# A change to a kernel

A Trainium2 kernel in raw Bass. Each change is traced through the code before it is run; then its result is given, and at the end why.

## The inputs

From the reference program:

~~~python
kernel_name = 'mk_xattn_ffn_d2_seqx_r8_94c3e8'
~~~

The reference program's inputs, by name, type and shape:

~~~text
x: float32 [2, 512, 128]
ctx_1024: float32 [2, 77, 128]
fside_Bx16_0: float32 [2, 16]
L0_xattn_ln1_w: float32 [128]
L0_xattn_ln1_b: float32 [128]
L0_xattn_ln2_w: float32 [128]
L0_xattn_ln2_b: float32 [128]
L0_xattn_Wq: float32 [128, 1024]
L0_xattn_Wkv: float32 [128, 2048]
L0_xattn_Wout: float32 [1024, 128]
L0_ffn_Ws: float32 [128, 8]
L0_ffn_bs: float32 [8]
L0_ffn_W1: float32 [8, 128, 512]
L0_ffn_b1: float32 [8, 512]
L0_ffn_W2: float32 [8, 512, 128]
L0_ffn_b2: float32 [8, 128]
L1_xattn_Wq: float32 [128, 128]
L1_xattn_bq: float32 [128]
L1_xattn_Wk: float32 [128, 128]
L1_xattn_bk: float32 [128]
L1_xattn_Wv: float32 [128, 128]
L1_xattn_bv: float32 [128]
L1_ffn_router_weight: float32 [32, 128]
L1_ffn_router_bias: float32 [32]
L1_ffn_gate_w: float32 [32, 64, 128]
L1_ffn_up_w: float32 [32, 64, 128]
L1_ffn_down_w: float32 [32, 128, 64]
L1_ffn_shared_gate_w: float32 [128, 128]
L1_ffn_shared_up_w: float32 [128, 128]
L1_ffn_shared_down_w: float32 [128, 128]
~~~

## The kernel

This version passes the check below. Parts that the changes do not touch are left out, as marked.

~~~python
from contextlib import ExitStack
import concourse.bass as bass
from concourse import mybir
ALU = mybir.AluOpType
ACT = mybir.ActivationFunctionType
X = mybir.AxisListType.X
F32 = mybir.dt.float32
BF16 = mybir.dt.bfloat16
I32 = mybir.dt.int32
F32R = mybir.dt.float32r
P = 128
B = 2
T = 8
TB = T // B
N = T * P
J = 77
BJ = B * J
H, DH = 16, 64
PAIRS = H // 2
JM, JR = 64, J - 64
RG = 8 * JR
NC = PAIRS + 2
HB = [6, 6, 4]
E0, F0 = 8, 512
FC = F0 // P
CAP = N // E0
SEARCH = 10
NM = 7
E1, I1 = 32, 64
NG, GE = 4, 8
CH = E1 * I1 // P
CHS = CH + 1
LEAD = 6
NHU, NHW = LEAD + 2, 3
EPS = 1e-5
def block_kernel(nc, x, ctx, ctx_t, cols, f_pair, f_head, row, w_kv, wq_t, w_out, w1, w2, b2, l1w, gate, up, down,
                 out):
    es = ExitStack()
    with es:
        def sb(name, shape, dt=F32):
            return es.enter_context(nc.sbuf_tensor(name, shape, dt))
        def sem(name):
            return es.enter_context(nc.semaphore(name))
        ps = es.enter_context(nc.psum_tensor("ps", [P, 8, 512], F32))
        def bank(b, a=0, n=512, p=P):
            return ps[0:p, b, a:a + n]
        def bank16(b):
            return ps[:, b, :].bitcast(BF16)
        xs = sb("xs", [P, T, P])
        z = sb("z", [P, T, P])
        zT = sb("zT", [P, N])
# ... lines 52 to 54 left out
        rstd = sb("rstd", [P, T])
# ... lines 56 to 58 left out
        ones16 = sb("ones16", [P, P], BF16)
        ones_row = sb("ones_row", [1, P])
# ... lines 61 to 66 left out
        earlier = sb("earlier", [P, NG, NG])
# ... lines 68 to 71 left out
        fp = sb("fp", [2, 2 * PAIRS])
# ... lines 73 to 79 left out
        l1q, l1kT, l1vT, rwT = lw[:, 0:P], lw[:, P:2 * P], lw[:, 2 * P:3 * P], lw[:, 3 * P:3 * P + E1]
        rwS = lw[:, 3 * P + E1:3 * P + E1 + E0]
# ... lines 82 to 84 left out
        def part_of(at, size, pattern, dt=F32, **dims):
            return region[:, at:at + size].bitcast(dt).rearrange(pattern, **dims)
# ... lines 87 to 91 left out
        scl = sb("scl", [P, PAIRS, B])
# ... lines 93 to 118 left out
        S = part_of(0, T * E0 * P // 2, "p (t e s) -> p t e s", BF16, t=T, e=E0)
        ST = part_of(T * E0 * P // 2, T * E0 * P // 2, "p (t e s) -> p t e s", BF16, t=T, e=E0)
# ... lines 121 to 128 left out
        c1 = sb("c1", [1, BJ])
        M1 = sb("M1", [P, BJ])
# ... lines 131 to 134 left out
        sc = sb("sc", [P, B, TB, E1])
# ... lines 136 to 148 left out
        W = TB * P
        first = ExitStack()
        with first:
            gs = first.enter_context(nc.sbuf_tensor("gs", [P, CHS * P], F32))
            us = first.enter_context(nc.sbuf_tensor("us", [P, CHS * P], F32))
            vmain = gs[:, 0:PAIRS * B * P].rearrange("p (c b k) -> p c b k", c=PAIRS, b=B)
            vrem = us[:, 0:2 * B * 5 * RG].rearrange("p (q b k) -> p q b k", q=2, b=B)
            M = first.enter_context(nc.sbuf_tensor("M", [P, B, H, J], F32))
            U = first.enter_context(nc.sbuf_tensor("U", [P, B, NC, P], F32))
            kT = first.enter_context(nc.sbuf_tensor("kT", [P, PAIRS, B, J], F32))
            wo = first.enter_context(nc.sbuf_tensor("wo", [P, PAIRS, P], F32))
            M_hi = first.enter_context(nc.sbuf_tensor("M_hi", [P, B, H, J], F32R))
            M_lo = first.enter_context(nc.sbuf_tensor("M_lo", [P, B, H, J], F32R))
            zq_hi = first.enter_context(nc.sbuf_tensor("zq_hi", [P, N], F32R))
            zq_lo = first.enter_context(nc.sbuf_tensor("zq_lo", [P, N], F32R))
# ... lines 164 to 167 left out
        z_hi = sb("z_hi", [P, N], F32R)
        z_lo = sb("z_lo", [P, N], F32R)
        w1s = sb("w1s", [P, E0, F0])
        w2s = sb("w2s", [P, E0, FC, P])
        hu = part_of(0, NHU * W, "p (s q) -> p s q", s=NHU)
        hw = part_of(NHU * W, NHW * W, "p (s q) -> p s q", s=NHW)
        sg = part_of((NHU + NHW) * W, 2 * W, "p (s q) -> p s q", s=2)
        yT = region[:, (NHU + NHW + 2) * W:(NHU + NHW + 3) * W]
        UB = [7, 3, 4, 6]
        ld = {k: sem("ld_" + k) for k in ("x", "ctx", "ctx_t", "cols", "fp", "fh", "row", "wk", "wv", "wq", "wo",
                                          "l1w", "w1", "w2", "b2", "gate", "up", "down")}
        pool_step = sem("pool_step")
        consts_ready = sem("consts_ready")
        moe_consts_ready = sem("moe_consts_ready")
        dve_step = sem("dve_step")
        act_step = sem("act_step")
        ctx_stats = sem("ctx_stats")
        ctx_rstd = sem("ctx_rstd")
        ln_stats = sem("ln_stats")
        ln_rstd = sem("ln_rstd")
        z_ready = sem("z_ready")
        fexp_done = sem("fexp_done")
        zc_ready = sem("zc_ready")
        zcT_done = sem("zcT_done")
        scl_ready = sem("scl_ready")
        xnT_ready = sem("xnT_ready")
        k_done = sem("k_done")
# ... lines 195 to 201 left out
        ks_read = sem("ks_read")
# ... lines 203 to 205 left out
        zT_ready = sem("zT_ready")
# ... lines 207 to 227 left out
        lg_done = sem("lg_done")
# ... lines 229 to 242 left out
        pv_sum = sem("pv_sum")
# ... lines 244 to 255 left out
        zhi_ready = sem("zhi_ready")
# ... lines 257 to 266 left out
        sig_ready = sem("sig_ready")
# ... lines 268 to 283 left out
        def _(sp):
            sp.dma_start(c_nat[:], ctx.rearrange("b j d -> j b d")).then_inc(ld["ctx"], 16)
            sp.dma_start(cl[:], cols).then_inc(ld["cols"], 16)
            sp.dma_start(wqT[:], wq_t.rearrange("(c p) d -> p c d", p=P)).then_inc(ld["wq"], 16)
            sp.dma_start(wv[:], w_kv[:, H * DH:2 * H * DH]).then_inc(ld["wv"], 16)
            sp.dma_start(fh[:], f_head).then_inc(ld["fh"], 16)
            sp.dma_start(wo[:], w_out.rearrange("(c p) d -> p c d", p=P)).then_inc(ld["wo"], 16)
            sp.dma_start(rw[:], row.broadcast_to([P, E0 + P + E1])).then_inc(ld["row"], 16)
            sp.wait_ge(crp_ready, 1)
            for part in range(3):
                sp.dma_start(crow[part:part + 1, :, :, :], crp[:, part, :, :]).then_inc(crow_ready, 16)
            sp.dma_start(cT[:], ctx_t).then_inc(ld["ctx_t"], 16)
            sp.dma_start(lw[:], l1w).then_inc(ld["l1w"], 16)
            sp.dma_start(b2s[:].rearrange("p e d -> p (e d)"), b2.broadcast_to([P, E0 * P])).then_inc(ld["b2"], 16)
            sp.wait_ge(u_done, 5)
            sp.dma_start(gs[:], gate).then_inc(ld["gate"], 16)
            sp.dma_start(us[:], up).then_inc(ld["up"], 16)
            sp.dma_start(dn[:], down).then_inc(ld["down"], 16)
            sp.wait_ge(s_done, 2 * T)
            sp.wait_ge(pv_done, T)
            sp.dma_start(w1s[:], w1.rearrange("p (e f) -> p e f", e=E0)).then_inc(ld["w1"], 16)
            sp.dma_start(w2s[:], w2.rearrange("p (e c d) -> p e c d", e=E0, c=FC)).then_inc(ld["w2"], 16)
            for b in range(B):
                sp.wait_ge(yo_ready, b + 1)
                sp.dma_start(out[b].rearrange("(t p) d -> p t d", p=P), xs[:, TB * b:TB * b + TB, :])\
                  .then_inc(stored, 16)
            sp.wait_ge(stored, 16 * B)
        @block.gpsimd
        def _(pool):
            steps = [0]
            def link(ins):
                steps[0] += 1
                ins.then_inc(pool_step, 1)
                pool.wait_ge(pool_step, steps[0])
# ... lines 318 to 327 left out
            g.memset(ones_row[:], 1.0)
            g.memset(ones16[:], 1.0).then_inc(consts_ready, 1)
            pool.wait_ge(ctx_stats, 1)
            link(g.tensor_scalar(rstdc[:], mvc[:, :, 1], EPS, None, ALU.add))
# ... lines 332 to 334 left out
            def ln(a, b, count):
                pool.wait_ge(ln_stats, count)
                link(g.tensor_scalar(veps[:, a:b], mv[:, a:b, 1], EPS, None, ALU.add))
                return g.tensor_tensor(rstd[:, a:b], veps[:, a:b], neghalf[:, a:b], ALU.pow)
            pool.wait_ge(ln_stats, 1)
            link(g.tensor_scalar(veps[:], mv[:, :, 1], 1.0 + EPS, EPS * EPS, ALU.mult, ALU.add))
            g.tensor_tensor(rstd[:], veps[:], neghalf[:], ALU.pow).then_inc(ln_rstd, 1)
            pool.wait_ge(ks_read, 1)
            for part in range(2):
                link(g.tensor_copy(crp[:, part], cr[:, part]))
# ... lines 345 to 358 left out
            def low_parts(b):
                pool.wait_ge(mhi_ready, b + 1)
                g.tensor_tensor(M_lo[:, b], M[:, b], M_hi[:, b].bitcast(F32), ALU.subtract).then_inc(mlo_ready, 1)
                pool.wait_ge(zqhi_ready, b + 1)
                r = slice(512 * b, 512 * b + 512)
                g.tensor_tensor(zq_lo[:, r], zT[:, r], zq_hi[:, r].bitcast(F32), ALU.subtract).then_inc(zqlo_ready, 1)
            low_parts(0)
            for i in range(T):
# ... lines 367 to 378 left out
                if i == T - 2:
                    ln(0, TB, 2).then_inc(ln_rstd, 1)
            ln(TB, T, 3).then_inc(ln_rstd, 1)
            pool.wait_ge(z_ready, 2 * T)
            for part in range(2):
# ... lines 384 to 398 left out
            for part in range(3):
                e = esel[part * E1:(part + 1) * E1, :]
                link(g.affine_select(out=e, in_=e, compare_op=ALU.is_ge, fill=0.0, base=0,
                                     pattern=[[1, CH * P]], channel_multiplier=-I1))
# ... lines 403 to 405 left out
            for k in range(2):
                for b in range(B):
                    ln(TB * b, TB * b + TB, 4 + 2 * k + b).then_inc(ln_rstd, 1)
            for b in range(B):
                pool.wait_ge(zhi_ready, b + 1)
                r = slice(512 * b, 512 * b + 512)
                g.tensor_tensor(z_lo[:, r], zT[:, r], z_hi[:, r].bitcast(F32), ALU.subtract).then_inc(zlo_ready, 1)
        @block.scalar
        def _(act):
            a = nc.scalar
            act.dma_start(wk[:], w_kv[:, 0:H * DH]).then_inc(ld["wk"], 16)
            act.dma_start(xs[:], x).then_inc(ld["x"], 16)
            act.dma_start(fp[:], f_pair).then_inc(ld["fp"], 16)
            act.wait_ge(consts_ready, 1)
            a.activation(ident16[:], ident[:], ACT.Copy).then_inc(ident16_ready, 1)
            for k in range(3):
                act.wait_ge(m_done, 2 * k + 1)
                nh = min(3, 8 - 3 * k)
                for b in range(B):
                    src = bank(3 + k, 0, nh * BJ).rearrange("p (h b j) -> p h b j", h=nh, b=B)
                    ins = a.activation(M[:, b, 6 * k:6 * k + 2 * nh:2, :], src[:, :, b, :], ACT.Copy)
                ins.then_inc(m_even, 1)
            act.wait_ge(ld["cols"], 16)
            for half in range(2):
                act.wait_ge(zT_done, half + 1)
                a.activation(zT[:, 512 * half:512 * half + 512], bank(7 if half == 0 else 2), ACT.Identity,
                             bias=cl[:, 3:4], scale=cl[:, 2:3]).then_inc(zT_ready, 1)
            def high_parts(b):
                if b == 0:
                    act.wait_ge(m_even, 3)
                    act.wait_ge(m_odd, 3)
                    act.wait_ge(zT_ready, 2)
                a.activation(M_hi[:, b], M[:, b], ACT.Copy).then_inc(mhi_ready, 1)
                a.activation(zq_hi[:, 512 * b:512 * b + 512], zT[:, 512 * b:512 * b + 512], ACT.Copy)\
                 .then_inc(zqhi_ready, 1)
            high_parts(0)
            act.wait_ge(vzero, 1)
            for k in range(4):
                act.wait_ge(vrem_ready, k + 1)
                for h2 in range(2):
                    r = slice(DH * h2, DH * h2 + DH)
# ... lines 447 to 449 left out
            def u_copy(k):
                b, half = divmod(k, 2)
                act.wait_ge(u_done, k + 1)
                a.activation(U[:, b, 4 * half:4 * half + 4, :],
                             bank(UB[k]).rearrange("p (c d) -> p c d", c=4), ACT.Copy).then_inc(u_main, 1)
            def exps(i):
                s = i % 2
                act.wait_ge(sub_done, 2 * i + 1)
                a.activation(pe_[:, s, 0:12, :], pe_[:, s, 0:12, :], ACT.Exp).then_inc(exp_done, 1)
                act.wait_ge(sub_done, 2 * i + 2)
                a.activation(pe_[:, s, 12:16, :], pe_[:, s, 12:16, :], ACT.Exp).then_inc(exp_done, 1)
            def evac(i):
                s = i % 2
                if i >= 2:
                    act.wait_ge(pv_done, i - 1)
                for k in range(3):
                    act.wait_ge(t_done, 3 * i + k + 1)
                    if k < 2:
                        a.activation(pT[:, s, 4 * k:4 * k + 4, :], bank(3 + k).rearrange("p (c q) -> p c q", c=4),
                                     ACT.Copy).then_inc(pT_ready, 1)
                    else:
                        a.activation(pT[0:RG, s, 8:10, :],
                                     bank(5, 0, 256, RG).rearrange("p (c q) -> p c q", c=2),
                                     ACT.Copy).then_inc(pT_ready, 1)
            def zcopy(half, k):
                act.wait_ge(zT_done, 2 * k + half + 1)
                a.activation(zT[:, 512 * half:512 * half + 512], bank(half), ACT.Copy).then_inc(zT_ready, 1)
            u_copy(0)
            exps(0)
# ... lines 479 to 488 left out
            zcopy(1, 1)
            act.wait_ge(lgs_ready, 1)
            a.activation(lg[:], lg[:], ACT.Exp).then_inc(lge_ready, 1)
            for t in range(T):
                act.wait_ge(st_done, t + 1)
                a.activation(ST[:, t].rearrange("p e s -> p (e s)"), bank16(3 + t % 2), ACT.Copy)\
                 .then_inc(ST_ready, 1)
            act.wait_ge(gather_done, 1)
            for half in range(2):
                a.activation(xin[:, 4 * half:4 * half + 4, :], bank(half).rearrange("p (e s) -> p e s", e=4),
                             ACT.Copy).then_inc(xin_ready, 1)
            for e in range(E0):
                act.wait_ge(h_done, e + 1)
                if e >= 2:
                    act.wait_ge(y_done, e - 1)
                for f in range(FC):
                    ins = a.activation(hg[:, e % 2, f, :], bank(5 + e % 2, P * f, P), ACT.Gelu_apprx_tanh,
# ... lines 506 to 509 left out
            for b in range(B):
                act.wait_ge(p1s_ready, b + 1)
                a.activation(p1[:, b], p1[:, b], ACT.Exp).then_inc(p1_ready, 1)
            for b in range(B):
                act.wait_ge(p1T_done, b + 1)
                a.activation(p1T[:, b], bank(3 + 3 * b, 0, TB * P, J), ACT.Copy).then_inc(p1T_ready, 1)
            for b in range(B):
                zcopy(b, 3)
                a.activation(z_hi[:, 512 * b:512 * b + 512], bank(b), ACT.Copy).then_inc(zhi_ready, 1)
            for b in range(B):
                act.wait_ge(rl_done, b + 1)
                a.activation(sc[:, b], bank(7, TB * E1 * b, TB * E1).rearrange("p (t e) -> p t e", t=TB), ACT.Sigmoid)\
                 .then_inc(sig_ready, 1)
            def weights_copy(b):
                act.wait_ge(wt_done, b + 1)
                a.activation(wT[:, 512 * b:512 * b + 512], bank16(7)[0:3 * E1, 512:1024], ACT.Copy)\
                 .then_inc(wT_ready, 1)
            for n in range(B * CHS):
                if n in (LEAD, CHS):
                    weights_copy(int(n == CHS))
                act.wait_ge(g_done, n + 1)
                if n >= 2:
                    act.wait_ge(hu_ready, n - 1)
                a.activation(sg[:, n % 2, :], bank(n % 2), ACT.Silu).then_inc(sg_ready, 1)
        @block.tensor
        def _(pe):
            mm = nc.tensor.matmul
            tr = nc.tensor.transpose
            pe.wait_ge(consts_ready, 1)
            pe.wait_ge(ld["fp"], 16)
            mm(bank(7, 0, 16), pair_sel[:], fp[:], start=True, stop=True).then_inc(fexp_done, 1)
            pe.wait_ge(zc_ready, 1)
            pe.wait_ge(scl_ready, 1)
            for b in range(B):
                ins = tr(bank(7, 64 + J * b, J), zc[:, b, :], ident[0:J, 0:J])
            ins.then_inc(zcT_done, 1)
            pe.wait_ge(xnT_ready, 1)
            pe.wait_ge(ld["wk"], 16)
            for k in range(3):
                for c in range(3 * k, min(3 * k + 3, PAIRS)):
                    ins = mm(bank(k, BJ * (c - 3 * k), BJ), wk[:, P * c:P * c + P], xnT[:], start=True, stop=True)
                ins.then_inc(k_done, 1)
            pe.wait_ge(wks_ready, 1)
            mm(bank(7, 0, BJ, H), wks[:], xnT[:], start=True, stop=True).then_inc(ks_done, 1)
            def trans_half(half, b, count):
                pe.wait_ge(z_ready, count)
                for t in range(4):
                    ins = tr(bank(b, P * t, P), z[:, 4 * half + t, :], ident[:])
                ins.then_inc(zT_done, 1)
            pe.wait_ge(ld["wq"], 16)
            for k in range(3):
                pe.wait_ge(kT_ready, k + 1)
                for h2 in range(2):
                    r = slice(DH * h2, DH * h2 + DH)
                    for c in range(3 * k, min(3 * k + 3, PAIRS)):
                        ins = mm(bank(3 + k if h2 == 0 else [6, 0, 1][k], BJ * (c - 3 * k), BJ), wqT[r, c, :],
                                 kT[r, c].rearrange("p b j -> p (b j)"), start=True, stop=True)
                    ins.then_inc(m_done, 1)
                if k == 1:
                    pe.wait_ge(ks_read, 1)
                    trans_half(0, 7, 4)
            trans_half(1, 2, 8)
            pe.wait_ge(ld["wv"], 16)
            for k in range(4):
                if k < 3:
                    pe.wait_ge(m_even, k + 1)
                else:
                    pe.wait_ge(m_odd, 1)
                for c in range(2 * k, 2 * k + 2):
                    ins = mm(bank(3 + k, BJ * (c - 2 * k), BJ), wv[:, P * c:P * c + P], xnT[:], start=True, stop=True)
                ins.then_inc(v_done, 1)
            def u_mains():
                pe.wait_ge(ld["wo"], 16)
                pe.wait_ge(vmain_ready, 4)
                pe.wait_ge(vrem_ready, 4)
                for k in range(4):
                    b, half = divmod(k, 2)
                    for c in range(4):
                        p = 4 * half + c
                        ins = mm(bank(UB[k], P * c, P), vmain[:, p, b, :], wo[:, p, :], start=True, stop=True)
                    ins.then_inc(u_done, 1)
            def u_rems():
                for b in range(B):
                    for q in range(2):
                        for c in range(4):
                            ins = mm(bank(5, P * (2 * b + q), P, RG), vrem[:, q, b, RG * c:RG * c + RG],
                                     wo[:, 4 * q + c, :], start=(c == 0), stop=(c == 3))
                ins.then_inc(u_done, 1)
            def scores(i):
                b = i // TB
                if i == 0:
                    pe.wait_ge(m_even, 3)
                    pe.wait_ge(m_odd, 3)
                    pe.wait_ge(zT_ready, 2)
                    pe.wait_ge(crow_ready, 16 * 3)
                if i == 2 or i == TB:
# ... lines 606 to 624 left out
            def turn(i):
                s = i % 2
                pe.wait_ge(nrm_done, i + 1)
                if i == 0:
                    pe.wait_ge(u_main, 4)
                    pe.wait_ge(u_rem, 1)
                else:
                    pe.wait_ge(pT_ready, 3 * i)
                for k in range(3):
                    for c in range(4 * k, min(4 * k + 4, NC)):
                        if c < PAIRS:
                            ins = tr(bank(3 + k, P * (c % 4), P), pn[:, s, P * c:P * c + P], ident[:])
                        else:
                            q = c - PAIRS
                            ins = tr(bank(5, P * q, P, RG), pn[:, s, H * JM + RG * q:H * JM + RG * q + RG], ident[:])
                    ins.then_inc(t_done, 1)
            def attend(i):
                s, b = i % 2, i // TB
                if i >= 2:
                    pe.wait_ge(x1_ready, i - 1)
                for c in range(NC):
                    if c % 4 == 0:
                        pe.wait_ge(pT_ready, 3 * i + c // 4 + 1)
                    r = P if c < PAIRS else RG
                    ins = mm(bank(6 + s, 0, P), pT[0:r, s, c, :], U[0:r, b, c, :], start=(c == 0), stop=(c == NC - 1))
                ins.then_inc(pv_done, 1)
# ... lines 651 to 653 left out
            u_rems()
            for i in range(2, T + 2):
                if i < T:
                    scores(i)
                if i == T + 1:
                    pe.wait_ge(sub_done, 2 * T)
                    trans_half(0, 0, T + 4)
                turn(i - 2)
                attend(i - 2)
            pe.wait_ge(ld["l1w"], 16)
            pe.wait_ge(ld["ctx_t"], 16)
            mm(bank(3, 0, BJ), l1kT, cT[:], start=True, stop=True).then_inc(l1k_done, 1)
            for b in range(B):
                ins = mm(bank(4, P * b, P, J), cT[:, J * b:J * b + J], l1vT, start=True, stop=True)
            ins.then_inc(l1v_done, 1)
            pe.wait_ge(l1k_ready, 1)
            mm(bank(5, 0, BJ), l1q, k1T[:], start=True, stop=True)
            mm(bank(5, 256, BJ, 1), cl[:, 4:5], k1T[:], start=True, stop=True).then_inc(l1m_done, 1)
            trans_half(1, 1, T + 8)
            pe.wait_ge(zT_ready, 4)
            for t in range(T):
                ins = mm(bank(2, E0 * t, E0), zT[:, P * t:P * t + P], rwS, start=True, stop=True)
            ins.then_inc(lg_done, 1)
            for k in range(SEARCH):
                pe.wait_ge(cmp_ready, k + 1)
                for t in range(T):
                    ins = mm(bank(7, 0, NM * E0), ones16[:], cmp[:, :, t, :], start=(t == 0), stop=(t == T - 1))
                ins.then_inc(cnt_done, 1)
            pe.wait_ge(ge_ready, 1)
            rank = bank(6, 0, 2 * T * E0).rearrange("p (g t e) -> p g t e", g=2, t=T)
            mm(rank, tri16[:], ge[:], start=True, stop=False, skip_group_check=True)
            for k in range(T - 1):
                for w in range(2):
                    mm(rank[:, w, k + 1:T, :], ones16[:],
                       ge[:, w, k, :].unsqueeze(1).broadcast_to([P, T - 1 - k, E0]),
                       start=False, stop=(k == T - 2), skip_group_check=True)
            for t in range(T):
                ins = mm(bank(7, 64, E0), ones16[:], ge[:, 0, t, :], start=(t == 0), stop=(t == T - 1))
            ins.then_inc(rank_done, 1)
            pe.wait_ge(zp_ready, 1)
            pe.wait_ge(prp_ready, 1)
            pe.wait_ge(ident16_ready, 1)
            for t in range(T):
                pe.wait_ge(S_ready, t + 1)
                for half in range(2):
                    for part in range(3):
                        ins = mm(bank(half), zp[:, part, t, :],
                                 S[:, t, 4 * half:4 * half + 4, :].rearrange("p e s -> p (e s)"),
                                 start=(t == 0 and part == 0), stop=(t == T - 1 and part == 2))
                for e in range(E0):
                    ins = mm(bank(2, 3 * e, 3), S[:, t, e, :], prp[:, t, e, :], start=(t == 0 and e == 0),
                             stop=(t == T - 1), skip_group_check=True)
                if t == T - 1:
                    ins.then_inc(gather_done, 1)
# ... lines 708 to 712 left out
            def expert_h(e):
                if e == 0:
                    pe.wait_ge(ld["w1"], 16)
                pe.wait_ge(xin_ready, e // 4 + 1)
                if e >= 2:
                    pe.wait_ge(hg_ready, e - 1)
                for f in range(FC):
                    ins = mm(bank(5 + e % 2, P * f, P), w1s[:, e, P * f:P * f + P], xin[:, e, :], start=True, stop=True)
                ins.then_inc(h_done, 1)
            def expert_y(e):
                if e == 0:
                    pe.wait_ge(ld["w2"], 16)
                pe.wait_ge(hg_ready, e + 1)
                if e >= 1:
                    pe.wait_ge(yp_ready, e)
                for f in range(FC):
                    ins = mm(bank(7, 128, P), hg[:, e % 2, f, :], w2s[:, e, f, :], start=(f == 0), stop=(f == FC - 1))
                ins.then_inc(y_done, 1)
            def scatter(e):
                pe.wait_ge(yp_ready, e + 1)
                if e == 0:
                    pe.wait_ge(ST_ready, T)
                for t in range(T):
                    for part in range(3):
                        ins = mm(bank(3 + t // 4, P * (t % 4), P), ST[:, t, e, :], yp[:, e % 2, part, :],
                                 start=(e == 0 and part == 0 and t % 4 == 0), stop=(e == E0 - 1),
                                 skip_group_check=True)
                    if t % 4 == 3:
                        ins.then_inc(sc_done, 1)
            expert_h(0)
            for e in range(E0):
                if e + 1 < E0:
                    expert_h(e + 1)
                expert_y(e)
                if e > 0:
                    scatter(e - 1)
            scatter(E0 - 1)
            pe.wait_ge(l1m_ready, 1)
            pe.wait_ge(l1v_ready, 1)
            pe.wait_ge(x2_ready, 1)
            for b in range(B):
                trans_half(b, b, 2 * T + 4 * b + 4)
            for b in range(B):
                pe.wait_ge(zT_ready, 5 + b)
                for t in range(TB):
                    mm(bank(2 + 2 * b, J * t, J), zT[:, P * (TB * b + t):P * (TB * b + t) + P], M1[:, J * b:J * b + J],
                       start=True, stop=False)
                    ins = mm(bank(2 + 2 * b, J * t, J), ones_row[:], c1[:, J * b:J * b + J], start=False, stop=True)
                ins.then_inc(s1_done, 1)
            for b in range(B):
                pe.wait_ge(p1_ready, b + 1)
                for t in range(TB):
                    ins = tr(bank(3 + 3 * b, P * t, P, J), p1[:, b, t, :], ident[:])
                ins.then_inc(p1T_done, 1)
            for b in range(B):
                pe.wait_ge(p1T_ready, b + 1)
                for t in range(TB):
                    ins = mm(bank(5 + 2 * b, P * t, P), p1T[:, b, P * t:P * t + P], v1[:, b, :], start=True, stop=True)
                ins.then_inc(pv1_done, 1)
            for b in range(B):
                trans_half(b, b, 3 * T + 4 * b + 4)
            pe.wait_ge(zT_ready, 8)
            pe.wait_ge(gate_split, 2)
            pe.wait_ge(ld["down"], 16)
            pe.wait_ge(esel_ready, 3)
            for b in range(B):
                if b == 1:
                    pe.wait_ge(sig_ready, 1)
                for t in range(TB):
                    q = TB * b + t
                    ins = mm(bank(7, E1 * q, E1), zT[:, P * q:P * q + P], rwT, start=True, stop=True)
                ins.then_inc(rl_done, 1)
            pe.wait_ge(sig_ready, 2)
            def weights(b):
                pe.wait_ge(wp_ready, b + 1)
                for t in range(TB):
                    ins = tr(bank16(7)[0:3 * E1, 512 + P * t:512 + P * t + P],
                             wp[:, t].rearrange("p a e -> p (a e)"), ident16[:])
                ins.then_inc(wt_done, 1)
            def by_parts(to, hi, lo, c, b):
                w, r = slice(P * c, P * c + P), slice(512 * b, 512 * b + 512)
                mm(to, hi[:, w], z_hi[:, r], start=True, stop=False)
                mm(to, hi[:, w], z_lo[:, r], start=False, stop=False)
                return mm(to, lo[:, w], z_hi[:, r], start=False, stop=True)
            def gate_up(n):
                b, c = divmod(n, CHS)
                if c == 0:
                    pe.wait_ge(zhi_ready, b + 1)
                    pe.wait_ge(zlo_ready, b + 1)
                if n >= 2:
                    pe.wait_ge(sg_ready, n - 1)
                by_parts(bank(n % 2), gate_hi, gate_lo, c, b).then_inc(g_done, 1)
                if n >= 2:
                    pe.wait_ge(hu_ready, n - 1)
                by_parts(bank(2 + n % 2), up_hi, up_lo, c, b).then_inc(u1_done, 1)
            def spread(n):
                b, c = divmod(n, CHS)
                if c == CH:
                    return
                m = CH * b + c
                if m >= 2:
                    pe.wait_ge(hw_ready, m - 1)
                pe.wait_ge(wT_ready, b + 1)
                mm(bank(4 + m % 2), esel[:, P * c:P * c + P], wT[:, 512 * b:512 * b + 512], start=True, stop=True)\
                    .then_inc(wb_done, 1)
            def down_mm(n):
                b, c = divmod(n, CHS)
                if c < CH:
                    pe.wait_ge(hw_ready, CH * b + c + 1)
                    rhs = hw[:, (CH * b + c) % NHW, :]
                else:
                    pe.wait_ge(hu_ready, n + 1)
                    rhs = hu[:, n % NHU, :]
                if c == 0 and b == 1:
                    pe.wait_ge(yT_ready, 1)
                mm(bank(6), dn[:, P * c:P * c + P], rhs, start=(c == 0), stop=(c == CH)).then_inc(dn_done, 1)
            def turn_back(b):
                pe.wait_ge(yT_ready, b + 1)
                pe.wait_ge(wT_ready, 2)
                for t in range(TB):
                    ins = tr(bank(7, P * t, P), yT[:, P * t:P * t + P], ident[:])
                ins.then_inc(yt_done, 1)
# ... lines 835 to 849 left out
        def _(dve):
            v = nc.vector
            steps = [0]
            def link(ins):
                steps[0] += 1
                ins.then_inc(dve_step, 1)
                dve.wait_ge(dve_step, steps[0])
            def stats(t0, t1):
                for t in range(t0, t1):
                    ins = v.bn_stats(st[:, t, :], xs[:, t, :])
                link(ins)
                for t in range(t0, t1):
                    ins = v.bn_aggr(mv[:, t, :], st[:, t, :])
                return ins
            def norm(t0, t1, r):
                for t in range(t0, t1):
                    v.tensor_scalar(z[:, t, :], xs[:, t, :], mv[:, t, 0:1], r[:, t:t + 1], ALU.subtract, ALU.mult)\
                     .then_inc(z_ready, 1)
            dve.wait_ge(ld["ctx"], 16)
# ... lines 869 to 871 left out
            for b in range(B):
                ins = v.bn_aggr(mvc[:, b, :], stc[:, b, :])
            ins.then_inc(ctx_stats, 1)
            dve.wait_ge(ctx_rstd, 1)
            dve.wait_ge(ctx_stats, 1)
            for b in range(B):
                ins = v.tensor_scalar(zc[:, b, :], c_nat[:, b, :], mvc[:, b, 0:1], rstdc[:, b:b + 1], ALU.subtract,
                                      ALU.mult)
            ins.then_inc(zc_ready, 1)
            dve.wait_ge(ld["x"], 16)
            stats(0, T).then_inc(ln_stats, 1)
            dve.wait_ge(fexp_done, 1)
            v.tensor_scalar(scl[:], bank(7, 0, 16).rearrange("p (c b) -> p c b", b=B), 1.0, DH ** -0.5, ALU.add,
                            ALU.mult).then_inc(scl_ready, 1)
            dve.wait_ge(ld["cols"], 16)
            dve.wait_ge(zcT_done, 1)
            v.tensor_scalar(xnT[:], bank(7, 64, BJ), cl[:, 0:1], cl[:, 1:2], ALU.mult, ALU.add).then_inc(xnT_ready, 1)
            dve.wait_ge(ld["wk"], 16)
            v.tensor_reduce(wks[:], wk[:].rearrange("p (h d) -> p h d", h=H), X, ALU.add).then_inc(wks_ready, 1)
            dve.wait_ge(scl_ready, 1)
            for k in range(3):
                dve.wait_ge(k_done, k + 1)
                c0, c1_ = 3 * k, min(3 * k + 3, PAIRS)
                v.tensor_tensor(kT[:, c0:c1_], bank(k, 0, BJ * (c1_ - c0)).rearrange("p (c b j) -> p c b j", b=B, j=J),
                                scl[:, c0:c1_, :].unsqueeze(3).broadcast_to([P, c1_ - c0, B, J]), ALU.mult)\
                 .then_inc(kT_ready, 1)
                if k == 1:
                    dve.wait_ge(ln_rstd, 1)
                    norm(0, TB, rstd)
            dve.wait_ge(ks_done, 1)
            dve.wait_ge(ld["fh"], 16)
            for b in range(B):
                ins = v.tensor_scalar(cr[:, 0, b, :], bank(7, J * b, J, H), fh[:, b:b + 1], DH ** -0.5, ALU.mult,
                                      ALU.mult)
            ins.then_inc(ks_read, 1)
            norm(TB, T, rstd)
            for k in range(3):
                dve.wait_ge(m_done, 2 * k + 2)
                nh = min(3, 8 - 3 * k)
                for b in range(B):
                    src = bank([6, 0, 1][k], 0, nh * BJ).rearrange("p (h b j) -> p h b j", h=nh, b=B)
                    ins = v.tensor_copy(M[:, b, 6 * k + 1:6 * k + 2 * nh:2, :], src[:, :, b, :])
                ins.then_inc(m_odd, 1)
            dve.wait_ge(vzero, 1)
            for k in range(4):
                dve.wait_ge(v_done, k + 1)
                for h2 in range(2):
                    r = slice(DH * h2, DH * h2 + DH)
                    src = ps[r, 3 + k, 0:2 * BJ].rearrange("p (c b j) -> p c b j", c=2, b=B)
                    for c in range(2):
                        pp = (2 * k + c) % 4
                        at = RG * pp + 2 * JR * pp + JR * h2
                        ins = v.tensor_copy(vrem[r, k // 2, :, at:at + JR], src[:, c, :, JM:J])
                ins.then_inc(vrem_ready, 1)
            SG = [(0, 12), (12, 16)]
            def sbank(g):
                if g == 0:
                    return ps[:, 0:2, 0:6 * J].rearrange("p k (h j) -> p k h j", j=J)
                return ps[:, 2:3, 0:4 * J].rearrange("p k (h j) -> p k h j", j=J)
            def submax(i):
                s = i % 2
                for g, (a, b) in enumerate(SG):
                    dve.wait_ge(s_done, 2 * i + g + 1)
                    k = 2 - g
                    link(v.tensor_reduce(mx1[:, s, a:b].rearrange("p (k h) -> p k h", k=k), sbank(g), X, ALU.max))
                    if i >= 2:
                        dve.wait_ge(nrm_done, i - 1)
                    h = (b - a) // k
                    v.tensor_tensor(pe_[:, s, a:b, :].rearrange("p (k h) j -> p k h j", k=k), sbank(g),
                                    mx1[:, s, a:b].rearrange("p (k h) -> p k h", k=k).unsqueeze(3)
                                    .broadcast_to([P, k, h, J]), ALU.subtract).then_inc(sub_done, 1)
            def sums(i):
                s = i % 2
                dve.wait_ge(exp_done, 2 * i + 2)
                link(v.tensor_reduce(sm1[:, s, :], pe_[:, s], X, ALU.add))
                v.reciprocal(rc1[:, s, :], sm1[:, s, :]).then_inc(rc_ready, 1)
            def resid(i):
                dve.wait_ge(pv_done, i + 1)
                v.tensor_tensor(xs[:, i, :], xs[:, i, :], bank(6 + i % 2, 0, P), ALU.add).then_inc(x1_ready, 1)
                if i > 0:
                    dve.wait_ge(x1_ready, i)
                    ins = v.bn_stats(st[:, i - 1, :], xs[:, i - 1, :])
                    if i == TB:
                        link(ins)
            def aggregate(t0, t1):
                for t in range(t0, t1):
                    ins = v.bn_aggr(mv[:, t, :], st[:, t, :])
                ins.then_inc(ln_stats, 1)
            for i in range(T + 3):
                if 1 <= i <= T:
# ... lines 962 to 972 left out
                if i == T:
                    dve.wait_ge(ln_rstd, 2)
                    dve.wait_ge(ln_stats, 2)
                    norm(0, TB, rstd)
            dve.wait_ge(x1_ready, T)
# ... lines 978 to 983 left out
            v.tensor_tensor(v1[:], bank(4, 0, 2 * P, J).rearrange("p (b d) -> p b d", b=B),
                            bv_b[0:J].unsqueeze(1).broadcast_to([J, B, P]), ALU.add).then_inc(l1v_ready, 1)
            dve.wait_ge(l1m_done, 1)
            v.tensor_copy(c1[:], bank(5, 256, BJ, 1))
            v.tensor_copy(M1[:], bank(5, 0, BJ)).then_inc(l1m_ready, 1)
            dve.wait_ge(ln_rstd, 3)
            norm(TB, T, rstd)
            dve.wait_ge(moe_consts_ready, 1)
# ... lines 992 to 994 left out
            link(v.memset(best[:], 0.0))
            dve.wait_ge(lg_done, 1)
            bt = lambda a: a.unsqueeze(2).broadcast_to([P, T, E0])
            link(v.tensor_tensor(lg[:], bank(2, 0, T * E0).rearrange("p (t e) -> p t e", t=T),
# ... lines 999 to 1003 left out
            link(v.reciprocal(sm8[:, 2, :], sm8[:, 1, :]))
            v.tensor_tensor(pr[:], lg[:], bt(sm8[:, 2, :]), ALU.mult).then_inc(pr_ready, 1)
            dve.wait_ge(pr_ready, 1)
            for k in range(SEARCH):
# ... lines 1008 to 1037 left out
            v.tensor_reduce(pv[:], bank(2, 0, 3 * E0).rearrange("p (e a) -> p e a", a=3), X, ALU.add)\
             .then_inc(pv_sum, 1)
            dve.wait_ge(pv_sum, 1)
            dve.wait_ge(ld["b2"], 16)
            for e in range(E0):
# ... lines 1043 to 1052 left out
            for b in range(B):
                dve.wait_ge(sc_done, 2 * (E0 - 1) + b + 1)
                link(v.tensor_tensor(xs[:, TB * b:TB * b + TB, :], xs[:, TB * b:TB * b + TB, :],
                                     bank(3 + b).rearrange("p (t d) -> p t d", t=TB), ALU.add))
                stats(TB * b, TB * b + TB).then_inc(ln_stats, 1)
            v.memset(sm4[:], 0.0).then_inc(x2_ready, 1)
            for b in range(B):
                dve.wait_ge(ln_rstd, 4 + b)
                norm(TB * b, TB * b + TB, rstd)
            dve.wait_ge(x2_ready, 1)
# ... lines 1063 to 1072 left out
            for b in range(B):
# ... lines 1074 to 1080 left out
                dve.wait_ge(x3_ready, b + 1)
                stats(TB * b, TB * b + TB).then_inc(ln_stats, 1)
            for b in range(B):
                dve.wait_ge(ln_rstd, 6 + b)
                norm(TB * b, TB * b + TB, rstd)
            by_group = sf[:].rearrange("p t (g k) -> p (t g) k", g=NG)
            def route_groups(b):
                dve.wait_ge(sig_ready, b + 1)
                link(v.tensor_tensor(sf[:], sc[:, b], rb_b.unsqueeze(1).broadcast_to([P, TB, E1]), ALU.add))
                hi4 = a4[:, 0].rearrange("p t g k -> p (t g) k")
# ... lines 1091 to 1104 left out
            def route_mask(b):
                mine = a1[:, 0].unsqueeze(3).broadcast_to([P, TB, NG, NG])
                other = a1[:, 0].unsqueeze(2).broadcast_to([P, TB, NG, NG])
                v.tensor_tensor(gg[:, 0], other, mine, ALU.is_gt)
                link(v.tensor_tensor(gg[:, 1], other, mine, ALU.is_equal))
                link(v.tensor_tensor(gg[:, 1], gg[:, 1], earlier[:].unsqueeze(1).broadcast_to([P, TB, NG, NG]),
                                     ALU.mult))
                link(v.tensor_tensor(gg[:, 0], gg[:, 0], gg[:, 1], ALU.add))
                link(v.tensor_reduce(gm[:, 0], gg[:, 0], X, ALU.add))
                link(v.tensor_scalar(gm[:, 1], gm[:, 0], 2.0, None, ALU.is_lt))
                link(v.tensor_tensor(by_group, by_group, gm[:, 1].rearrange("p t g -> p (t g)").unsqueeze(2)
                                     .broadcast_to([P, TB * NG, GE]), ALU.mult))
# ... lines 1117 to 1144 left out
            def mul_up(n):
                dve.wait_ge(sg_ready, n + 1)
                dve.wait_ge(u1_done, n + 1)
                if n >= NHU and (n - NHU) % CHS == CH:
                    dve.wait_ge(dn_done, n - NHU + 1)
                v.tensor_tensor(hu[:, n % NHU, :], sg[:, n % 2, :], bank(2 + n % 2), ALU.mult).then_inc(hu_ready, 1)
            def mul_w(n):
                b, c = divmod(n, CHS)
                if c == CH:
                    return
                m = CH * b + c
                dve.wait_ge(hu_ready, n + 1)
                dve.wait_ge(wb_done, m + 1)
                if m >= NHW:
                    dve.wait_ge(dn_done, n - NHW + 1)
                v.tensor_tensor(hw[:, m % NHW, :], hu[:, n % NHU, :], bank(4 + m % 2), ALU.mult).then_inc(hw_ready, 1)
            def add_out(b):
                dve.wait_ge(yt_done, b + 1)
                v.tensor_tensor(xs[:, TB * b:TB * b + TB, :], xs[:, TB * b:TB * b + TB, :],
                                bank(7).rearrange("p (t d) -> p t d", t=TB), ALU.add).then_inc(yo_ready, 1)
            ROUTE = [route_groups, route_mask, route_top, route_weights]
# ... lines 1166 to 1183 left out
def kernel(**inputs):
# ... lines 1185 to 1215 left out
    for name, a in per.items():
        a = np.ascontiguousarray(a)
        arrays[f"in_{name}_dram"] = a
        args.append(nc.dram_tensor(f"in_{name}_dram", a.shape, mb.dt.from_np(a.dtype), kind="ExternalInput").ap())
    args.append(nc.dram_tensor("out_0_dram", (B, TB * P, P), F32, kind="ExternalOutput").ap())
# ... lines 1221 to 1224 left out
~~~

## The check

Each version is built for the chip and then run in the instruction-level simulator with its race detector on. The run must end, and the outputs must be finite and agree with the reference within bounds. A version can fail by a data race, a semaphore race, a deadlock, NaN or inf, wrong values, a read of memory that it has not written, or a refusal by the build. The simulator fills memory that was never written with NaN and refuses most reads of bytes that still belong to an earlier tile.

## Change 1, to the kernel above

~~~diff
--- before.py
+++ after.py
@@ -174,6 +174,7 @@
         sg = part_of((NHU + NHW) * W, 2 * W, "p (s q) -> p s q", s=2)
         yT = region[:, (NHU + NHW + 2) * W:(NHU + NHW + 3) * W]
         UB = [7, 3, 4, 6]
+        WARM = [12, 4, 8, 4, 12, 8, 18, 8, 3, 18]
         ld = {k: sem("ld_" + k) for k in ("x", "ctx", "ctx_t", "cols", "fp", "fh", "row", "wk", "wv", "wq", "wo",
                                           "l1w", "w1", "w2", "b2", "gate", "up", "down")}
         pool_step = sem("pool_step")
@@ -414,8 +415,8 @@
         def _(act):
             a = nc.scalar
             act.dma_start(wk[:], w_kv[:, 0:H * DH]).then_inc(ld["wk"], 16)
+            act.dma_start(fp[:], f_pair).then_inc(ld["fp"], 16)
             act.dma_start(xs[:], x).then_inc(ld["x"], 16)
-            act.dma_start(fp[:], f_pair).then_inc(ld["fp"], 16)
             act.wait_ge(consts_ready, 1)
             a.activation(ident16[:], ident[:], ACT.Copy).then_inc(ident16_ready, 1)
             for k in range(3):
@@ -518,7 +519,7 @@
                 a.activation(z_hi[:, 512 * b:512 * b + 512], bank(b), ACT.Copy).then_inc(zhi_ready, 1)
             for b in range(B):
                 act.wait_ge(rl_done, b + 1)
-                a.activation(sc[:, b], bank(7, TB * E1 * b, TB * E1).rearrange("p (t e) -> p t e", t=TB), ACT.Sigmoid)\
+                a.activation(sc[:, b], bank(7 - 2 * b, 0, TB * E1).rearrange("p (t e) -> p t e", t=TB), ACT.Sigmoid)\
                  .then_inc(sig_ready, 1)
             def weights_copy(b):
                 act.wait_ge(wt_done, b + 1)
@@ -535,11 +536,14 @@
         def _(pe):
             mm = nc.tensor.matmul
             tr = nc.tensor.transpose
+            def keep_clock(n, b):
+                for _ in range(n):
+                    mm(bank(b), ones16[:], ones16[:].unsqueeze(1).broadcast_to([P, 4, P]), start=True, stop=True)
             pe.wait_ge(consts_ready, 1)
+            keep_clock(WARM[0], 6)
             pe.wait_ge(ld["fp"], 16)
             mm(bank(7, 0, 16), pair_sel[:], fp[:], start=True, stop=True).then_inc(fexp_done, 1)
             pe.wait_ge(zc_ready, 1)
-            pe.wait_ge(scl_ready, 1)
             for b in range(B):
                 ins = tr(bank(7, 64 + J * b, J), zc[:, b, :], ident[0:J, 0:J])
             ins.then_inc(zcT_done, 1)
@@ -550,6 +554,7 @@
                     ins = mm(bank(k, BJ * (c - 3 * k), BJ), wk[:, P * c:P * c + P], xnT[:], start=True, stop=True)
                 ins.then_inc(k_done, 1)
             pe.wait_ge(wks_ready, 1)
+            pe.wait_ge(scl_ready, 1)
             mm(bank(7, 0, BJ, H), wks[:], xnT[:], start=True, stop=True).then_inc(ks_done, 1)
             def trans_half(half, b, count):
                 pe.wait_ge(z_ready, count)
@@ -565,10 +570,6 @@
                         ins = mm(bank(3 + k if h2 == 0 else [6, 0, 1][k], BJ * (c - 3 * k), BJ), wqT[r, c, :],
                                  kT[r, c].rearrange("p b j -> p (b j)"), start=True, stop=True)
                     ins.then_inc(m_done, 1)
-                if k == 1:
-                    pe.wait_ge(ks_read, 1)
-                    trans_half(0, 7, 4)
-            trans_half(1, 2, 8)
             pe.wait_ge(ld["wv"], 16)
             for k in range(4):
                 if k < 3:
@@ -578,6 +579,9 @@
                 for c in range(2 * k, 2 * k + 2):
                     ins = mm(bank(3 + k, BJ * (c - 2 * k), BJ), wv[:, P * c:P * c + P], xnT[:], start=True, stop=True)
                 ins.then_inc(v_done, 1)
+            pe.wait_ge(ks_read, 1)
+            trans_half(0, 7, 4)
+            trans_half(1, 2, 8)
             def u_mains():
                 pe.wait_ge(ld["wo"], 16)
                 pe.wait_ge(vmain_ready, 4)
@@ -660,7 +664,13 @@
                     trans_half(0, 0, T + 4)
                 turn(i - 2)
                 attend(i - 2)
+            def logits(half):
+                pe.wait_ge(zT_ready, 3 + half)
+                for t in range(TB * half, TB * half + TB):
+                    ins = mm(bank(2, E0 * t, E0), zT[:, P * t:P * t + P], rwS, start=True, stop=True)
+                return ins
             pe.wait_ge(ld["l1w"], 16)
+            logits(0)
             pe.wait_ge(ld["ctx_t"], 16)
             mm(bank(3, 0, BJ), l1kT, cT[:], start=True, stop=True).then_inc(l1k_done, 1)
             for b in range(B):
@@ -670,15 +680,15 @@
             mm(bank(5, 0, BJ), l1q, k1T[:], start=True, stop=True)
             mm(bank(5, 256, BJ, 1), cl[:, 4:5], k1T[:], start=True, stop=True).then_inc(l1m_done, 1)
             trans_half(1, 1, T + 8)
-            pe.wait_ge(zT_ready, 4)
-            for t in range(T):
-                ins = mm(bank(2, E0 * t, E0), zT[:, P * t:P * t + P], rwS, start=True, stop=True)
-            ins.then_inc(lg_done, 1)
+            keep_clock(WARM[1], 6)
+            logits(1).then_inc(lg_done, 1)
+            keep_clock(WARM[2], 6)
             for k in range(SEARCH):
                 pe.wait_ge(cmp_ready, k + 1)
                 for t in range(T):
                     ins = mm(bank(7, 0, NM * E0), ones16[:], cmp[:, :, t, :], start=(t == 0), stop=(t == T - 1))
                 ins.then_inc(cnt_done, 1)
+                keep_clock(WARM[3], 6)
             pe.wait_ge(ge_ready, 1)
             rank = bank(6, 0, 2 * T * E0).rearrange("p (g t e) -> p g t e", g=2, t=T)
             mm(rank, tri16[:], ge[:], start=True, stop=False, skip_group_check=True)
@@ -690,6 +700,7 @@
             for t in range(T):
                 ins = mm(bank(7, 64, E0), ones16[:], ge[:, 0, t, :], start=(t == 0), stop=(t == T - 1))
             ins.then_inc(rank_done, 1)
+            keep_clock(WARM[4], 3)
             pe.wait_ge(zp_ready, 1)
             pe.wait_ge(prp_ready, 1)
             pe.wait_ge(ident16_ready, 1)
@@ -739,6 +750,7 @@
                                  skip_group_check=True)
                     if t % 4 == 3:
                         ins.then_inc(sc_done, 1)
+            keep_clock(WARM[5], 5)
             expert_h(0)
             for e in range(E0):
                 if e + 1 < E0:
@@ -749,26 +761,33 @@
             scatter(E0 - 1)
             pe.wait_ge(l1m_ready, 1)
             pe.wait_ge(l1v_ready, 1)
+            pe.wait_ge(pv_sum, 1)
+            keep_clock(WARM[6], 7)
             pe.wait_ge(x2_ready, 1)
             for b in range(B):
                 trans_half(b, b, 2 * T + 4 * b + 4)
+                mm(bank(2 + 2 * b, 0, TB * J).rearrange("p (t j) -> p t j", t=TB), ones_row[:],
+                   c1[:, J * b:J * b + J].unsqueeze(1).broadcast_to([1, TB, J]), start=True, stop=False,
+                   skip_group_check=True)
             for b in range(B):
                 pe.wait_ge(zT_ready, 5 + b)
                 for t in range(TB):
-                    mm(bank(2 + 2 * b, J * t, J), zT[:, P * (TB * b + t):P * (TB * b + t) + P], M1[:, J * b:J * b + J],
-                       start=True, stop=False)
-                    ins = mm(bank(2 + 2 * b, J * t, J), ones_row[:], c1[:, J * b:J * b + J], start=False, stop=True)
+                    ins = mm(bank(2 + 2 * b, J * t, J), zT[:, P * (TB * b + t):P * (TB * b + t) + P],
+                             M1[:, J * b:J * b + J], start=False, stop=(t == TB - 1), skip_group_check=True)
                 ins.then_inc(s1_done, 1)
+            keep_clock(WARM[7], 7)
             for b in range(B):
                 pe.wait_ge(p1_ready, b + 1)
                 for t in range(TB):
                     ins = tr(bank(3 + 3 * b, P * t, P, J), p1[:, b, t, :], ident[:])
                 ins.then_inc(p1T_done, 1)
+            keep_clock(WARM[8], 7)
             for b in range(B):
                 pe.wait_ge(p1T_ready, b + 1)
                 for t in range(TB):
                     ins = mm(bank(5 + 2 * b, P * t, P), p1T[:, b, P * t:P * t + P], v1[:, b, :], start=True, stop=True)
                 ins.then_inc(pv1_done, 1)
+            keep_clock(WARM[9], 2)
             for b in range(B):
                 trans_half(b, b, 3 * T + 4 * b + 4)
             pe.wait_ge(zT_ready, 8)
@@ -776,14 +795,12 @@
             pe.wait_ge(ld["down"], 16)
             pe.wait_ge(esel_ready, 3)
             for b in range(B):
-                if b == 1:
-                    pe.wait_ge(sig_ready, 1)
                 for t in range(TB):
                     q = TB * b + t
-                    ins = mm(bank(7, E1 * q, E1), zT[:, P * q:P * q + P], rwT, start=True, stop=True)
+                    ins = mm(bank(7 - 2 * b, E1 * t, E1), zT[:, P * q:P * q + P], rwT, start=True, stop=True)
                 ins.then_inc(rl_done, 1)
-            pe.wait_ge(sig_ready, 2)
             def weights(b):
+                pe.wait_ge(sig_ready, 2)
                 pe.wait_ge(wp_ready, b + 1)
                 for t in range(TB):
                     ins = tr(bank16(7)[0:3 * E1, 512 + P * t:512 + P * t + P],
@@ -878,16 +895,14 @@
                 ins = v.tensor_scalar(zc[:, b, :], c_nat[:, b, :], mvc[:, b, 0:1], rstdc[:, b:b + 1], ALU.subtract,
                                       ALU.mult)
             ins.then_inc(zc_ready, 1)
-            dve.wait_ge(ld["x"], 16)
-            stats(0, T).then_inc(ln_stats, 1)
-            dve.wait_ge(fexp_done, 1)
-            v.tensor_scalar(scl[:], bank(7, 0, 16).rearrange("p (c b) -> p c b", b=B), 1.0, DH ** -0.5, ALU.add,
-                            ALU.mult).then_inc(scl_ready, 1)
             dve.wait_ge(ld["cols"], 16)
             dve.wait_ge(zcT_done, 1)
             v.tensor_scalar(xnT[:], bank(7, 64, BJ), cl[:, 0:1], cl[:, 1:2], ALU.mult, ALU.add).then_inc(xnT_ready, 1)
             dve.wait_ge(ld["wk"], 16)
             v.tensor_reduce(wks[:], wk[:].rearrange("p (h d) -> p h d", h=H), X, ALU.add).then_inc(wks_ready, 1)
+            dve.wait_ge(fexp_done, 1)
+            v.tensor_scalar(scl[:], bank(7, 0, 16).rearrange("p (c b) -> p c b", b=B), 1.0, DH ** -0.5, ALU.add,
+                            ALU.mult).then_inc(scl_ready, 1)
             dve.wait_ge(scl_ready, 1)
             for k in range(3):
                 dve.wait_ge(k_done, k + 1)
@@ -895,16 +910,14 @@
                 v.tensor_tensor(kT[:, c0:c1_], bank(k, 0, BJ * (c1_ - c0)).rearrange("p (c b j) -> p c b j", b=B, j=J),
                                 scl[:, c0:c1_, :].unsqueeze(3).broadcast_to([P, c1_ - c0, B, J]), ALU.mult)\
                  .then_inc(kT_ready, 1)
-                if k == 1:
-                    dve.wait_ge(ln_rstd, 1)
-                    norm(0, TB, rstd)
             dve.wait_ge(ks_done, 1)
             dve.wait_ge(ld["fh"], 16)
             for b in range(B):
                 ins = v.tensor_scalar(cr[:, 0, b, :], bank(7, J * b, J, H), fh[:, b:b + 1], DH ** -0.5, ALU.mult,
                                       ALU.mult)
             ins.then_inc(ks_read, 1)
-            norm(TB, T, rstd)
+            dve.wait_ge(ld["x"], 16)
+            stats(0, T).then_inc(ln_stats, 1)
             for k in range(3):
                 dve.wait_ge(m_done, 2 * k + 2)
                 nh = min(3, 8 - 3 * k)
@@ -912,6 +925,8 @@
                     src = bank([6, 0, 1][k], 0, nh * BJ).rearrange("p (h b j) -> p h b j", h=nh, b=B)
                     ins = v.tensor_copy(M[:, b, 6 * k + 1:6 * k + 2 * nh:2, :], src[:, :, b, :])
                 ins.then_inc(m_odd, 1)
+            dve.wait_ge(ln_rstd, 1)
+            norm(0, T, rstd)
             dve.wait_ge(vzero, 1)
             for k in range(4):
                 dve.wait_ge(v_done, k + 1)
~~~

### Trace

1. The hunks, in order.
 - `WARM`, a list of ten counts.
 - ACT queue: the `fp` load moves ahead of the `xs` load.
 - ACT Sigmoid reads `bank(7 - 2 * b, 0, 256)`, so bank 7 and then bank 5.
 - PE: `keep_clock(n, b)` writes a full bank; `WARM[0]` goes to bank 6. The `scl_ready` wait moves from before the `zc` transposes to before the `ks` matmul.
 - PE: `trans_half(0, 7, 4)` and `trans_half(1, 2, 8)` move behind the `wv` matmuls.
 - PE: `logits` is split in halves (bank 2, `zT_ready` 3 and 4). `keep_clock` goes to bank 6 around the search, bank 3 after the rank and bank 5 before `expert_h(0)`.
 - PE: a `pv_sum` wait; warm matmuls in bank 7; the `c1` term written first in banks 2 and 4 with `M1` accumulated on it; warm matmuls in banks 7, 7 and 2.
 - PE: router logits go to banks 7 and 5. The waits on `sig_ready` 1 and 2 leave the straight line, and `sig_ready` 2 goes into `weights(b)`.
 - DVE: `scl` moves after `wks`, `stats(0, T)` after `ks_read`, and `norm(0, T)` after the odd `M` copies.

2. `keep_clock` operands: the stationary `ones16` is [128,128] bf16 and the moving [128,4,128] has a zero step, 512 columns in all. The output is 512 fp32 = 2 KiB, one bank. `pe.wait_ge(consts_ready, 1)` follows the memset of `ones16`. Legal and written.

3. Is bank 7 safe at the start without the early `scl_ready` wait? `fexp` writes columns 0-15 and the transposes write 64-217, all on PE in order. DVE reads `xnT` after `zcT_done`, then `scl`. The Trainium skill states that `first_mm` clears bits and not data, so columns 0-15 survive. The next PE write to bank 7 is `ks`, behind `xnT_ready` and the moved `scl_ready`. The wait moved along with the read.

4. Can the moved transposes deadlock? DVE now runs kT, `ks_read`, stats, three `m_odd` copies, the `ln_rstd` 1 wait, then eight norms. PE's `wv` loop needs `m_even` 1..3 and `m_odd` 1, and ACT issues `m_even` before its `zT_done` wait. Pool's `ln_stats` 1 comes from stats, which needs only `ld["x"]`; Pool's later `ks_read` was already given. `z_ready` then reaches 8 and PE proceeds. The transposes use banks 7 and 2: bank 7's `cr` read precedes `ks_read`, and bank 2's kT read precedes `kT_ready` 3. No cycle in the printed lines.

5. `logits(0)` in bank 2: the last `sbank` read is covered by `pe.wait_ge(sub_done, 2 * T)` at i = 9. `zT_ready` 3 is the third ACT copy; `rwS` follows `ld["l1w"]`. The call that makes count 3 is in left-out lines before `zcopy(1, 1)`; its place is not guessed. `logits(1)` waits for 4 and carries `lg_done`.

6. Warm bank 6 after `trans_half(1, 1, T + 8)`: z_ready 16 comes from a norm behind `dve.wait_ge(x1_ready, T)`, so `resid(6)`'s read of bank 6 is over. In the search, DVE has no printed read of bank 6, and PE writes the rank there only later. Warm bank 5: DVE's `c1`/`M1` reads precede that same norm, and the skill calls the VectorE queue strict FIFO. These hold.

7. The `c1` rewrite. Bank 2 was read into `pv`; `pv_sum` 1 closes it. Bank 4 was read by the scatter add; `x2_ready` comes after the linked adds. The first matmul writes columns 0-307 with start=True and sets their bits. For t = 0, 1, 2 and 3 the `M1` matmul adds at 0, 77, 154 and 231 with start=False. The transposes between go to banks 0 and 1. `c1` is [1,77] broadcast to [1,4,77], legal. The sum is the same. Columns without a final stop match the rank group, where t = 0 never receives stop=True.

8. Warm bank 7 before `x2_ready`: `scatter(E0 - 1)` waited `yp_ready` 8, after y was consumed. The next two warm groups come before `pv1` uses bank 7. Warm bank 2 after `pv1` follows `p1_ready`, whose input came out of bank 2. Closed as far as printed.

9. Router logits: b = 0 fills bank 7 columns 0-255, b = 1 fills bank 5 columns 0-255, and ACT reads the same places after `rl_done` 1 and 2. The `pv1` reads of banks 5 and 7 are over, since z_ready 3T+8 follows `x3_ready` 2. With two banks, the removed `sig_ready` 1 wait is not needed. `weights` writes bank 7 and `spread` writes bank 5, both behind `sig_ready` 2. Banks 5 and 7 hold.

10. What else did the straight-line `pe.wait_ge(sig_ready, 2)` order? ACT runs, for b = 0, `zcopy(0, 3)` then z_hi from bank 0 → `zhi_ready` 1. For b = 1 it runs `zcopy(1, 3)` from bank 1 → `zT_ready` 8, then `a.activation(z_hi[...], bank(b), ACT.Copy)` reading bank 1 → `zhi_ready` 2. Both Sigmoids follow. So `sig_ready` 2 used to imply that the bank 1 read for z_hi was finished.

11. Question: what now orders `gate_up(1)`'s write of bank 1 after that read? PE waits `zT_ready` 8, which is signalled one ACT instruction before the read. It then waits `gate_split`, `ld["down"]` and `esel_ready`, none of which comes from that copy. `gate_up(0)` has b = 0, c = 0: it waits `zhi_ready` 1 and `zlo_ready` 1 and writes bank 0. Pool's first `z_lo` waits only for `zhi_ready` 1. `gate_up(1)` has divmod(1, 17) = (0, 1): c is not 0 and n < 2, so there is no wait at all, and `by_parts(bank(1), ...)` writes bank 1. `zhi_ready` 2 is waited only at n = 17.

12. Could `weights(0)` come before `gate_up(1)` and bring back the wait? Lines 835 to 849 are left out. The printed shape points the other way: ACT does `weights_copy(0)` at n = LEAD = 6, and `NHU` = LEAD + 2 holds products made before weights exist. `gate_up(0)` to about `gate_up(5)` therefore run ahead of `weights(0)`. Timing may usually hide the overlap, since Pool's `z_lo` takes a while, but no semaphore orders it.

13. Weighing: the other moves close on printed waits. The one opening is PE writing bank 1 against ACT reading bank 1 for z_hi of batch 1, same bank and all quadrants, which the skill describes as a collision the hardware does not arbitrate. The forecast is that the race detector reports an unordered PSUM access there; the reserve is the unprinted main loop.

Verdict before the run: it fails with a data race (chance of passing: 13 in 100).

### Result

The version failed with a data race.

~~~text
PsumBankConflict: PSUM bank conflict (core 0): PE WRITE(ps) and the earlier Activation READ(ps) both use PSUM bank 1, partitions 0-31, and nothing orders them: the earlier instruction is Activation instruction #123 and engine PE is only synchronized with Activation instructions through #122.
Prior Instruction I-470 : ACT Activation out=[dt.float32r@z_hi_set+512:[[1024, 128], [1, 512]]] in=[dt.float32@ps_set+512:[[4096, 128], [1, 512]], 0, 1, 0] func=ActivationFunctionType.Copy  update:S[zhi_ready]++1
Current Instruction I-1831 :  PE Matmult out=[dt.float32@ps_set+512:[[4096, 128], [1, 512]]] in=[dt.float32r@z_hi_set:[[1024, 128], [1, 512]], dt.float32r@gate_hi_set+128:[[2176, 128], [1, 128]]] start_tensor_calc=True stop_tensor_calc=False tile_size=(128, 128) tile_position=(0, 0) 
~~~

## Trying a fix

Steps 10 and 11 found this. Activation #123, I-470, is the batch 1 `z_hi` copy from bank 1; PE write I-1831 is the `gate_hi` matmul of `gate_up(1)`. That call needs `zhi_ready` 2 before its first write; waiting there leaves the router free of `sig_ready`.

~~~diff
--- before.py
+++ after.py
@@ -817,4 +817,6 @@
                     pe.wait_ge(zhi_ready, b + 1)
                     pe.wait_ge(zlo_ready, b + 1)
+                if n == 1:
+                    pe.wait_ge(zhi_ready, 2)
                 if n >= 2:
                     pe.wait_ge(sg_ready, n - 1)
~~~

`zhi_ready` 2 is signalled by the very read named in the message, so bank 1 is ordered for `gate_up(1)`. Later writes of bank 1 follow in PE order. The signal needs only the transposes and ACT copies already issued, so no cycle arises. Banks 2 and 3 were evacuated before `p1_ready` and `p1T_ready`. The remaining risk is a later fault in left-out routing or loop lines that this one hid. Chance of passing: 88 in 100.

The patched version passed the check.

The run confirms the wait at `n == 1` and met no second fault; the patched version was not run on a chip. The patch cures the fault and gives up only the overlap of `gate_up(1)` with the bank 1 copy. That bank 2 was evacuated before `p1_ready` rests on left-out lines. A `zhi_ready` 2 wait after `pe.wait_ge(zT_ready, 8)` would also do, but holds the router logits and `gate_up(0)` too.

## Why change 1 failed

What protected bank 1 before the change was queue order on ACT: both Sigmoids come after both `z_hi` copies, so the straight-line `sig_ready` 2 wait covered reads that it did not name.

The ordering rule comes from the code and the message. The Trainium skill says that a TensorE write and a ScalarE access to one bank and quadrant at the same time raise a collision error, and that the reader mostly gets wrong data. A chip is exposed whenever the two overlap; how often they would is not run.

The trace in hindsight. The forecast was right, and for the real cause. Steps 10 and 11 decided it: they named what the moved `sig_ready` 2 wait had covered, then took `divmod(1, 17)` = (0, 1) to show that no wait remains. Steps 1 and 9 miscount a width: `TB * E1` = 4 * 32 = 128, so the Sigmoid reads `bank(7 - 2 * b, 0, 128)` and each half of the router logits fills columns 0-127, not 0-255. The conclusion of step 9 does not rest on that width. Step 12 inferred the place of `weights(0)` from `LEAD` and `NHU`, since the main loop is left out; the message settles that nothing orders the pair. Step 5 left open where the call for `zT_ready` 3 stands. The trace named no second fault, and the run of the patched version, which keeps all the other moves, showed none.

To carry over. When a wait is moved later or removed, list the earlier accesses that its count implied, including reads that merely precede the increment in queue order. For each one that conflicts with an access that the wait no longer precedes, find the order that remains.
